# A change to a kernel

A Trainium2 kernel in raw Bass. Each change is traced through the code before it is run; then its result is given, and at the end why.

## The inputs

From the reference program:

~~~python
kernel_name = 'mk_conv_seq_d2_conv_nchw384_r2_5b8438'
~~~

The reference program's inputs, by name, type and shape:

~~~text
x: float32 [16, 192, 56, 56]
L0_conv_pw_w: float32 [192, 192]
L0_conv_pw_g: float32 [192]
L0_conv_pw_b: float32 [192]
L0_conv_pw_m: float32 [192]
L0_conv_pw_v: float32 [192]
L0_conv_dwk_w: float32 [192, 1, 13, 13]
L0_conv_dwk_g: float32 [192]
L0_conv_dwk_b: float32 [192]
L0_conv_dwk_m: float32 [192]
L0_conv_dwk_v: float32 [192]
L0_conv_dw1_w: float32 [192]
L0_conv_dw1_g: float32 [192]
L0_conv_dw1_b: float32 [192]
L0_conv_dw1_m: float32 [192]
L0_conv_dw1_v: float32 [192]
L1_conv_ln1_g: float32 [192]
L1_conv_ln1_b: float32 [192]
L1_conv_ln2_g: float32 [192]
L1_conv_ln2_b: float32 [192]
L1_conv_gamma1: float32 [192]
L1_conv_gamma2: float32 [192]
L1_conv_att_alpha: float32 [4]
L1_conv_att_w1: float32 [192, 1, 1, 1]
L1_conv_att_w3: float32 [192, 1, 3, 3]
L1_conv_att_w5: float32 [192, 1, 5, 5]
L1_conv_att_wk: float32 [192, 192]
L1_conv_att_wv: float32 [192, 192]
L1_conv_att_wr: float32 [192, 192]
L1_conv_att_wo: float32 [192, 192]
L1_conv_sp_decay: float32 [2, 192]
L1_conv_sp_first: float32 [2, 192]
L1_conv_ffn_alpha: float32 [4]
L1_conv_ffn_w1: float32 [192, 1, 1, 1]
L1_conv_ffn_w3: float32 [192, 1, 3, 3]
L1_conv_ffn_w5: float32 [192, 1, 5, 5]
L1_conv_ffn_wk: float32 [768, 192]
L1_conv_ffn_wv: float32 [192, 768]
L1_conv_ffn_wr: float32 [192, 192]
~~~

## The kernel

This version passes the check below. Parts that the changes do not touch are left out, as marked.

~~~python
from contextlib import ExitStack
import concourse.bass as bass
from concourse import mybir
F32 = mybir.dt.float32
F32R = mybir.dt.float32r
ALU = mybir.AluOpType
ACT = mybir.ActivationFunctionType
AX_X = mybir.AxisListType.X
C = 192
W = 56
HW = W * W
CT = 96
KT = C // CT
HID = 4 * C
HT = HID // 128
G = 8
NG = C // G
PJ = W // 2
K13, K5, K3 = 13, 5, 3
PITCH = 62
PXC = 2 * W
PXP = PITCH + W
JC = 4
NCH = PJ // JC
TC = JC * PXC
NQ = NCH
UNITS = 2 * NQ
ROWS_AT = [3, 5, 6, 8, 9, 11, 12]
RESIDUAL_AT = [5, 7, 8, 10, 11, 12, 13]
RING = 4
QT = HW // NQ
QW = W // NQ
LN_EPS = 1e-5
BN_EPS = 1e-5
NEG = -1e30
VEC = ["pw_v", "dwk_v", "dw1_v", "pw_g", "dwk_g", "dw1_g", "pw_b", "dwk_b", "dw1_b",
       "pw_m", "dwk_m", "dw1_m", "dw1_w", "ln1_g", "ln1_b", "ln2_g", "ln2_b", "gamma1", "gamma2",
       "dec0", "dec1", "first0", "first1"]
NV = len(VEC)
V = {n: i for i, n in enumerate(VEC)}
def band(k):
    dmax = (k // 2 + 1) // 2
    centre = 2 * PITCH * dmax + PXP - 1
    return dmax, centre, 2 * centre + 2, 2 * PITCH * 2 * dmax + PXP
def free(ap, pattern, offset=0):
    return bass.AP(ap.tensor, ap.offset + offset, [list(ap.ap[0])] + pattern)
def dram(t, offset, pattern):
    return bass.AP(t.tensor, offset, pattern)
def taps_view(ap, k, centre):
    return free(ap, [[PITCH, k], [1, k]], centre - (k // 2) * (PITCH + 1))
def rounded(ap):
    return ap.bitcast(F32R)
def split_matmul(pe, bank, w, x, start, stop):
    (w_hi, w_lo), (x_hi, x_lo) = ([rounded(p) for p in t] for t in (w, x))
    pe.matmul(bank, w_hi, x_hi, start=start, stop=False)
    pe.matmul(bank, w_hi, x_lo, start=False, stop=False)
    return pe.matmul(bank, w_lo, x_hi, start=False, stop=stop)
class Mem:
    def __init__(self, nc, ctx):
        self.nc, self.ctx = nc, ctx
    def sb(self, name, shape, dt=F32):
        return self.ctx.enter_context(self.nc.sbuf_tensor(name, shape, dt))
    def ps(self, name, shape=(128, 512)):
        return self.ctx.enter_context(self.nc.psum_tensor(name, list(shape), F32))
    def sem(self, name):
        return self.ctx.enter_context(self.nc.semaphore(name))
def pair_batch(t, B, b, offset=None):
    row = B * G * PJ
    return dram(t, b * G * PJ if offset is None else offset, [[row, PXC], [PXC * row, NG], [1, G * PJ]])
def pair_group(t, B, g):
    row = B * G * PJ
    return dram(t, g * PXC * row, [[row, PXC], [1, row]])
def copy_pairs(eng, to, of, signal):
    for r in range(2):
        tile, rest = slice(r * PITCH, r * PITCH + W), r * W
        part = []
        for ap in (to, of):
            dims = [list(d) for d in ap.ap]
            if dims[0][1] == PXP:
                part.append(ap[tile])
            else:
                part.append(bass.AP(ap.tensor, ap.offset + rest * dims[0][0], [[dims[0][0], W]] + dims[1:]))
        eng.dma_start(part[0], part[1]).then_inc(signal, 16)
def by_group(t):
    return t[:, :, :].rearrange("p (g c) j -> p g (c j)", g=NG)
def prepare(nc, ins, keep, wpw, shift_pw, f13_d, f5a_d, f5f_d, sa_d, sf_d, bias_d):
    with ExitStack() as ctx:
        m = Mem(nc, ctx)
        bcv = m.sb("bcv", [128, NV, C])
        colv = m.sb("colv", [CT, KT, NV])
        alph = m.sb("alph", [CT, 8])
        dwk = m.sb("dwk", [CT, KT, K13 * K13])
        w5 = m.sb("w5", [CT, 2, KT, K5 * K5])
        w3 = m.sb("w3", [CT, 2, KT, K3 * K3])
        w1 = m.sb("w1", [CT, 2, KT])
        _, c13, l13, _ = band(K13)
        _, c5, l5, _ = band(K5)
        f13 = m.sb("f13", [CT, KT, l13])
        f5 = m.sb("f5", [CT, 2, KT, l5])
        n5 = band(K5)[3]
        run = m.sb("f5_running", [CT, 2, KT, 1 + l5])
        box = m.sb("f5_box", [CT, l5])
        edge = m.sb("f5_edge", [CT, 2, KT, n5])
        sd = m.sb("sd", [128, 3, C])
        sc = m.sb("sc", [128, 3, C])
        sh = m.sb("sh", [128, 3, C])
        cd = m.sb("cd", [CT, KT, 3])
        cs = m.sb("cs", [CT, KT, 3])
        c1 = m.sb("c1", [CT, KT])
        uw = m.sb("uw", [128, 2, 2])
        rates = m.sb("rates", [128, 2, 4])
# ... lines 112 to 114 left out
        step = m.sem("prep_steps")
# ... lines 116 to 145 left out
        def _(dve):
# ... lines 147 to 157 left out
            dve.scalar_tensor_tensor(uw[:, :, :], rates[:, :, 2:4], 1.0 / HW,
                                     keep.decay[:, :, :], ALU.mult, ALU.add).then_inc(var_ready, 1)
# ... lines 160 to 176 left out
            for k in range(KT):
                link(dve.tensor_scalar(taps_view(f13[:, k, :], K13, c13),
                                       dwk[:, k, :].rearrange("p (a b) -> p a b", a=K13),
                                       cs[:, k, 1:2], None, ALU.mult))
                mid = f13[:, k, c13:c13 + 1]
                link(dve.tensor_add(mid, mid, c1[:, k:k + 1]))
            for s in range(2):
                a = [alph[:, 4 * s + n:4 * s + n + 1] for n in range(4)]
                for k in range(KT):
                    link(dve.tensor_scalar(taps_view(f5[:, s, k, :], K5, c5),
                                           w5[:, s, k, :].rearrange("p (a b) -> p a b", a=K5),
                                           a[3], None, ALU.mult))
                    inner = taps_view(f5[:, s, k, :], K3, c5)
                    link(dve.scalar_tensor_tensor(inner, w3[:, s, k, :].rearrange("p (a b) -> p a b", a=K3),
                                                  a[2], inner, ALU.mult, ALU.add))
                    mid = f5[:, s, k, c5:c5 + 1]
                    link(dve.scalar_tensor_tensor(mid, w1[:, s, k:k + 1], a[1], mid, ALU.mult, ALU.add))
                    link(dve.tensor_add(mid, mid, a[0]))
            link(dve.memset(run[:, :, :, 0:1], 0.0))
            for s in range(2):
                gain, bias = V[f"ln{s + 1}_g"], V[f"ln{s + 1}_b"]
                for k in range(KT):
# ... lines 199 to 204 left out
                    link(dve.tensor_scalar(edge[:, s, k, :], edge[:, s, k, :], colv[:, k, bias:bias + 1], None, ALU.mult))
                    link(dve.tensor_scalar(taps, taps, colv[:, k, gain:gain + 1], None, ALU.mult))
# ... lines 207 to 287 left out
def depthwise(nc, B, name, src, parts, k, f_d, dst, bias_d, stats, flipped=False):
# ... lines 289 to 291 left out
    with ExitStack() as ctx:
# ... lines 293 to 313 left out
        part = [m.sb(f"{name}_part{n}", [PXP, B, PJ]) for n in range(2)]
# ... lines 315 to 322 left out
        def channel(i, n):
            group = n // G
            return group % 2, n % G, i * (2 * G) + (n + 1), i + (group // 2 + 1)
# ... lines 326 to 331 left out
        def _(sp):
            def place(g):
                return [g * (PXC * B * G * PJ), g * G, g * (G * length)]
            def load_input(at, u):
                whole = raw[u][:, :, :, :].rearrange("p b c j -> p (b c j)")
                group = dram(src, at[0], [[B * G * PJ, PXC], [1, B * G * PJ]])
                if parts == PXC:
                    sp.dma_start(whole[0:PXC], group).then_inc(in_loaded[u], 16)
                else:
                    copy_pairs(sp, whole, group, in_loaded[u])
# ... lines 342 to 393 left out
        def _(dve):
# ... lines 395 to 403 left out
            with dve.Fori(0, NG // 2) as i:
                for u in range(2):
                    dve.wait_ge(ps_free, i * (2 * G) + (G * (u + 2)))
                    dve.wait_ge(summed, i * 4 + (2 * u + 2))
                    dve.tensor_reduce(part[0][:, :, :], by_pixel(out[u]), AX_X, ALU.add).then_inc(reduced, 1)
                    dve.wait_ge(reduced, i * 4 + (2 * u + 1))
                    dve.tensor_add(s1[:, :], s1[:, :], flat(part[0])).then_inc(summed, 1)
                    dve.tensor_mul(sq[:, :, :, :], out[u][:, :, :, :], out[u][:, :, :, :]).then_inc(out_read, 1)
                    dve.wait_ge(out_read, i * 2 + (u + 3))
                    dve.tensor_reduce(part[1][:, :, :], by_pixel(sq), AX_X, ALU.add).then_inc(reduced, 1)
                    dve.wait_ge(reduced, i * 4 + (2 * u + 2))
                    dve.tensor_add(s2[:, :], s2[:, :], flat(part[1])).then_inc(summed, 1)
# ... lines 416 to 454 left out
def omni(nc, B, name, src, f_d, s_d, dst, rs, ms):
# ... lines 456 to 458 left out
    with ExitStack() as ctx:
# ... lines 460 to 485 left out
        H = G // 2
# ... lines 487 to 489 left out
        def channel(i, n):
            group = n // G
            return group % 2, n % G, i * (2 * G) + (n + 1), i + (group // 2 + 1)
        @block.sync
        def _(sp):
            def place(g):
                return [g * (PXC * B * G * PJ), g * (G * length), g * (G * cols)]
            def load_input(at, u):
                whole = raw[u][:, :, :, :].rearrange("p b c j -> p (b c j)")
                group = dram(src, at[0], [[B * G * PJ, PXC], [1, B * G * PJ]])
                copy_pairs(sp, whole, group, in_loaded[u])
# ... lines 501 to 546 left out
        def _(dve):
# ... lines 548 to 555 left out
            def scale(i, g, half):
                u, _, number, loads = channel(i, g * G)
                part = slice(half * H, (half + 1) * H)
                if half == 0:
                    dve.wait_ge(in_loaded[u], loads * IN_LOADS)
                    dve.wait_ge(conv_done, number + (G - 1))
                dve.tensor_mul(by_image(z[u][:, part]), raw[u][:, :, part, :], free(rs_ps, [[PJ, B], [0, H], [1, PJ]])
                               ).then_inc(scaled, 1)
            def centre_(i, g, half):
                v = z[g % 2][:, half * H:(half + 1) * H].rearrange("p c j b -> p c (j b)")
                dve.wait_ge(scaled, i * 4 + (2 * g + half + 1))
# ... lines 567 to 579 left out
            for step in (scale, centre_):
                for half in range(2):
                    step(0, 0, half)
# ... lines 583 to 621 left out
def norm_scales(nc, name, s1, s2, minus_one, s1_d=None, s2_d=None, kept_d=None):
    with ExitStack() as ctx:
# ... lines 624 to 631 left out
        step = m.sem(f"{name}_steps")
# ... lines 633 to 646 left out
        def _(dve):
# ... lines 648 to 655 left out
            dve.scalar_tensor_tensor(s2[:, :], s2[:, :], 1.0 / C, t[:, :], ALU.mult, ALU.subtract
# ... lines 657 to 672 left out
def turned(bank, rows):
    return free(bank[0:rows, :], [[PXC, JC], [-1, PXC]], PXC - 1)
def by_pixel(ap):
    return ap.rearrange("p (j r w) -> p j r w", j=JC, r=2)
def attention(nc, B, keep, mix_d, y_d, sy_d, tok_d, s1_d, s2_d):
    LOW, END = 128, C - 128
    TILES = 3 * (B // 2)
    XR = NCH + 2
    CY = C + 1
    with ExitStack() as ctx:
# ... lines 683 to 686 left out
        x_low = m.sb("mixT_low", [LOW, XR, TC])
        x_end = m.sb("mixT_ends", [2 * END, NCH, TC])
        kS = m.sb("k_all", [128, 2, HW])
        vS = m.sb("v_all", [128, 2, HW])
        rS = m.sb("r_all", [128, 4, HW])
# ... lines 692 to 701 left out
        sr_done = m.sem("receptance_ready")
        g_done = m.sem("wkv_gated")
# ... lines 704 to 731 left out
        wkv_done = m.sem("wkv_divided")
        block = ctx.enter_context(nc.Block())
        def need(eng, sem, value):
            if value > 0:
                eng.wait_ge(sem, value)
        columns_at = [p for p in range(UNITS) if p not in ROWS_AT]
        class Unit:
            def __init__(self, n, step, rows, q, position):
                self.n, self.step, self.rows, self.q, self.position = n, step, rows, q, position
                self.tile = step if rows else step - 1
                self.slot, self.way = n % RING, 0 if rows else 1
                part = 1 if self.tile % 3 == 1 else 0
                self.bonus = keep.bonus[:, part, self.way:self.way + 1]
                self.decay = keep.decay[:, part, self.way:self.way + 1]
                self.decay_ps = decay_ps[:, 2 * part + self.way:2 * part + self.way + 1]
            def count(self, before=0):
                return self.n + 1 - before
        steps, line = [], []
        for step in range(TILES + 1):
            if step == 0:
                places = [(True, q, NQ + q) for q in range(NQ)]
            elif step == TILES:
                places = [(False, q, q) for q in range(NQ)]
            else:
                places = [(True, ROWS_AT.index(p), p) if p in ROWS_AT else (False, columns_at.index(p), p)
                          for p in range(UNITS)]
            steps.append([Unit(len(line) + a, step, *place) for a, place in enumerate(places)])
            line += steps[-1]
        unit_of = {(unit.tile, unit.rows, unit.q): unit for unit in line}
# ... lines 761 to 766 left out
        for step in range(TILES):
            for t in range(-2, NCH):
# ... lines 769 to 771 left out
                if t + 2 < NCH:
                    for half in range(turns(step)):
                        entry["turn", step, t + 2, half] = len(entry)
        def bank(e):
            return zu_ps[e % 2]
        def low_slot(image, t):
            return (NCH * image + t) % XR
        def finished(step):
            pair, kind = divmod(step - 3, 3)
            return 2 * pair + kind if step >= 3 and kind < 2 else None
        def group_at(step, position):
            if step == TILES:
                return position - 1 if position > 0 else None
            return RESIDUAL_AT.index(position) if position in RESIDUAL_AT else None
        def part_of(t, unit):
            if unit.rows:
                return t[:, unit.tile % 2, unit.q * QT:(unit.q + 1) * QT].rearrange("p (a b) -> p a b", b=W)
            by_column = t[:, unit.tile % 2, :].rearrange("p (r w) -> p w r", r=W)
            return by_column[:, unit.q * QW:(unit.q + 1) * QW, :]
        def grid(t):
            return t[:, 0:QT].rearrange("p (a b) -> p a b", b=W)
        @block.sync
        def _(sp):
            row = B * G * PJ
            LG, EG = LOW // G, END // G
            def groups(t, b, first, count):
                return dram(t, b * G * PJ + first * PXC * row, [[row, PXC], [PXC * row, count], [1, G * PJ]])
            def in_groups(t, count):
                return t.rearrange("p (g c) j -> p g (c j)", g=count)
            def load_low(image):
                sp.dma_start(in_groups(X0[:, :, :], LG), groups(mix_d, image, 0, LG)).then_inc(x_loaded, 16)
            def load_ends(pair):
                for n in range(2):
                    sp.dma_start(in_groups(X2[:, n * END:(n + 1) * END, :], EG), groups(mix_d, 2 * pair + n, LG, EG)
                                 ).then_inc(ends_loaded, 16)
            def load_y(image):
                sp.dma_start(in_groups(Y[:, 0:C, :], NG), groups(y_d, image, 0, NG)).then_inc(y_loaded, 16)
                sp.dma_start(Y[:, C, :], dram(sy_d, image * PJ, [[B * PJ, PXC], [1, PJ]])).then_inc(y_loaded, 16)
            def store(image):
                sp.wait_ge(sq_done, PJ * (image + 1))
                sp.dma_start(groups(tok_d, image, 0, NG), in_groups(Y[:, 0:C, :], NG)).then_inc(stored, 16)
                for d, t in ((s1_d, Y[:, C, :]), (s2_d, s2[:, :])):
                    sp.dma_start(dram(d, image * PJ, [[B * PJ, PXC], [1, PJ]]), t).then_inc(stored, 16)
                sp.wait_ge(stored, 48 * (image + 1))
                if image + 1 < B:
                    load_y(image + 1)
            load_low(0)
            load_ends(0)
            load_y(0)
            for step in range(TILES + 2):
                pair, kind = divmod(step, 3)
                if step < TILES and kind < 2 and 2 * pair + kind + 1 < B:
                    sp.wait_ge(bank_ready, entry["turn", step, NCH - 1, turns(step) - 1] + 1)
                    load_low(2 * pair + kind + 1)
                    if kind == 0 and 2 * pair + 2 < B:
                        load_ends(pair + 1)
                if finished(step) is not None:
                    store(finished(step))
        @block.tensor
        def _(pe):
            def turn(step, t):
                for half in range(turns(step)):
                    e = entry["turn", step, t, half]
                    need(pe, bank_read, e - 1)
                    for jj in range(JC):
                        tr = pe.transpose(bank(e)[:, jj * PXC:(jj + 1) * PXC], (X0, X2)[half][:, :, JC * t + jj],
                                          keep.ident[0:PXC, 0:PXC])
                    tr.then_inc(bank_ready, 1)
            def project(step, t):
                pair, kind = divmod(step, 3)
                low = [x_low[:, low_slot(2 * pair + n, t), :] for n in range(2)]
                for o in range(3):
                    e = entry["project", step, t, o]
                    need(pe, bank_read, e - 1)
                    to = bank(e)
                    if kind == 1:
                        for n in range(2):
                            pe.matmul(to[n * END:(n + 1) * END, 0:TC], keep.w_low[:, o, LOW:C], low[n],
                                      start=True, stop=False)
                    else:
                        pe.matmul(to[:, 0:TC], keep.w_low[:, o, 0:LOW], low[kind // 2], start=True, stop=False)
                    part = (0, 2, 1)[kind]
                    pe.matmul(to[:, 0:TC], keep.w_end[:, o, part * 128:(part + 1) * 128], x_end[:, t, :],
                              start=False, stop=True).then_inc(bank_ready, 1)
            def project_out(image, group):
                pair, n = divmod(image, 2)
                att = [rS[:, tile % 4, :] for tile in (3 * pair + 2 * n, 3 * pair + 1)]
                if group == 0:
                    pe.wait_ge(g_done, 3 * pair + 2 + n)
                for jp in (2 * group, 2 * group + 1):
                    need(pe, tok_done, image * (PJ // 2) + jp - 1)
                    for q in range(2):
                        j = 2 * jp + q
                        to = o_ps[jp % 2][0:PXC, q * CY:(q + 1) * CY]
                        pe.matmul(to, att[0][:, PXC * j:PXC * (j + 1)], keep.wo[:, 0, :], start=True, stop=False)
                        mm = pe.matmul(to, att[1][:, PXC * j:PXC * (j + 1)], keep.wo[:, 1 + n, :],
                                       start=False, stop=True)
                    mm.then_inc(out_ps_ready, 1)
            for step in range(TILES + 2):
                done = finished(step)
                if step < TILES:
                    pair, kind = divmod(step, 3)
                    if kind < 2:
                        pe.wait_ge(x_loaded, 16 * (2 * pair + kind + 1))
                    if kind == 0:
                        pe.wait_ge(ends_loaded, 32 * (pair + 1))
                    for t in range(2):
                        turn(step, t)
                    for t in range(NCH):
                        project(step, t)
                        if t + 2 < NCH:
                            turn(step, t + 2)
                        if t > 1 and done is not None:
                            project_out(done, t - 2)
                    if done is not None:
                        project_out(done, NCH - 2)
                        project_out(done, NCH - 1)
                elif done is not None:
                    for group in range(NCH):
                        project_out(done, group)
        @block.scalar
        def _(act):
            def mix(step, t, half):
                if t >= NCH or half >= turns(step):
                    return
                e = entry["turn", step, t, half]
                pair, kind = divmod(step, 3)
                to = (x_low[:, low_slot(2 * pair + kind, t), :], x_end[:, t, :])[half]
                act.wait_ge(bank_ready, e + 1)
                act.activation(to, turned(bank(e), 128), ACT.Copy).then_inc(bank_read, 1)
            def evacuate(step, t, o):
                if t == 0 and o == 0:
                    need(act, g_done, step - 1)
                e = entry["project", step, t, o]
                act.wait_ge(bank_ready, e + 1)
                to = (kS[:, step % 2, :], vS[:, step % 2, :], rS[:, step % 4, :])[o]
                act.activation(to[:, TC * t:TC * (t + 1)], bank(e)[:, 0:TC], ACT.Copy).then_inc(bank_read, 1)
            def receptance(step):
                act.wait_ge(bank_read, entry["project", step, NCH - 1, 2] + 1)
                act.activation(rS[:, step % 4, :], rS[:, step % 4, :], ACT.Sigmoid).then_inc(sr_done, 1)
                act.preload_act_table_set("natural_log_exp_and_others")
            def input_factor(unit):
                act.wait_ge(e_arg, unit.count())
                act.activation(E[unit.slot][:, :], E[unit.slot][:, :], ACT.Exp).then_inc(e_exp, 1)
            def decay_factor(unit):
                act.wait_ge(a_arg, unit.count())
                need(act, p_done, unit.count(2))
                act.activation(A[unit.slot % 2][:, 0:QT], AX[unit.slot % 2][:, :], ACT.Exp, bias=unit.decay
                               ).then_inc(a_exp, 1)
            def log(unit):
                e = E[unit.slot][:, :]
                act.wait_ge(d_done, unit.count())
                act.activation(e, e, ACT.Ln).then_inc(ln_done, 1)
            def invert(unit):
                e = E[unit.slot][:, :]
                act.wait_ge(ln_done, unit.count())
                act.activation(e, e, ACT.Exp, scale=-1.0).then_inc(rec_done, 1)
            def column_k(unit):
                if unit is None or unit.rows:
                    return
                if unit.q == 0:
                    act.wait_ge(bank_read, entry["project", unit.tile, NCH - 1, 0] + 1)
                need(act, wkv_done, unit.count(RING))
                act.activation(grid(E[unit.slot]), part_of(kS, unit), ACT.Copy).then_inc(kt_done, 1)
            def squares(image, group):
                for j in range(JC * group, JC * (group + 1)):
                    act.wait_ge(tok_done, image * (PJ // 2) + j // 2 + 1)
                    need(act, sq_done, image * PJ + j)
                    act.activation(junk[:, :], Y[:, 0:C, j], ACT.Square, accum_out=s2[:, j:j + 1]
                                   ).then_inc(sq_done, 1)
            for step in range(TILES + 1):
                done = finished(step)
                rows = step < TILES
                if rows:
                    for half in range(2):
                        mix(step, 0, half)
                if step == 0:
                    for half in range(2):
                        mix(step, 1, half)
                    for t in range(2):
                        for o in range(3):
                            evacuate(step, t, o)
                        for half in range(2):
                            mix(step, t + 2, half)
                    input_factor(line[0])
                    decay_factor(line[0])
                for unit in steps[step]:
                    after, second = near(unit, 1), near(unit, 2)
                    t = second.q if second is not None and second.rows and second.step == step else None
                    column_k(second)
                    if t is not None:
                        evacuate(step, t, 0)
                    if after is not None:
                        input_factor(after)
                    if t is not None:
                        evacuate(step, t, 1)
                    if after is not None:
                        decay_factor(after)
                    if t is not None:
                        evacuate(step, t, 2)
                    log(unit)
                    if t is not None:
                        mix(step, t + 2, 0)
                    invert(unit)
                    if t is not None:
                        mix(step, t + 2, 1)
                    if rows and step and unit.position == 0:
                        for half in range(2):
                            mix(step, 1, half)
                    if rows and unit.position == UNITS - 3:
                        receptance(step)
                    if done is not None:
                        group = group_at(step, unit.position - 1)
                        if group is not None:
                            squares(done, group)
                if done is not None:
                    if step == TILES:
                        squares(done, NCH - 2)
                    squares(done, NCH - 1)
            for group in range(NCH):
                squares(B - 1, group)
        @block.gpsimd
        def _(pool):
            def exponents(unit):
                need(pool, wkv_done, unit.count(RING))
                pool.wait_ge(o_done, unit.count())
                o, e = O[unit.slot], E[unit.slot]
                k = kS[:, unit.tile % 2, unit.q * QT:(unit.q + 1) * QT] if unit.rows else e[:, :]
                pool.tensor_tensor(e[:, :], k, o[:, 1:1 + QT], ALU.subtract).then_inc(e_arg, 1)
                pool.wait_ge(carry_done, unit.count())
                need(pool, a_exp, unit.count(2))
                pool.tensor_tensor(AX[unit.slot % 2][:, :], o[:, 0:QT], o[:, 1:1 + QT], ALU.subtract
                                   ).then_inc(a_arg, 1)
            def weigh(unit):
                if unit.rows:
                    pool.wait_ge(bank_read, entry["project", unit.tile, unit.q, 1] + 1)
                    need(pool, wkv_done, unit.count(2))
                else:
                    pool.wait_ge(wkv_done, max(unit.count(2), unit_of[unit.tile, True, NQ - 1].count()))
                pool.wait_ge(e_exp, unit.count())
                pool.tensor_tensor(grid(EV[unit.slot % 2]), grid(E[unit.slot]), part_of(vS, unit), ALU.mult
                                   ).then_inc(ev_done, 1)
            def divide(unit):
                pool.wait_ge(n_done, unit.count())
                pool.wait_ge(rec_done, unit.count())
                pool.tensor_tensor(part_of(vS, unit), grid(EV[unit.slot % 2]), grid(E[unit.slot]), ALU.mult
                                   ).then_inc(wkv_done, 1)
            exponents(line[0])
            for unit in line:
                before, after = near(unit, -1), near(unit, 1)
                at_once = unit.step == 1 and unit.position == 0
                if at_once:
                    divide(before)
                weigh(unit)
                if after is not None:
                    exponents(after)
                if before is not None and not at_once:
                    divide(before)
            divide(line[-1])
        @block.vector
        def _(dve):
            dve.tensor_copy(decay_ps, keep.decay[:, :, :].rearrange("p k n -> p (k n)")).then_inc(decay_kept, 1)
            dve.wait_ge(decay_kept, 1)
            def run_max(unit):
                if unit.rows:
                    dve.wait_ge(bank_read, entry["project", unit.tile, unit.q, 0] + 1)
                    k = kS[:, unit.tile % 2, unit.q * QT:(unit.q + 1) * QT]
                else:
                    dve.wait_ge(kt_done, unit.tile * NQ + unit.q + 1)
                    k = E[unit.slot][:, :]
                o = O[unit.slot]
                if unit.q == 0:
                    dve.memset(o[:, 0:1], NEG).then_inc(carry_done, 1)
                    start = NEG
                else:
                    former = unit_of[unit.tile, unit.rows, unit.q - 1]
                    dve.wait_ge(o_done, former.count())
                    start = O[former.slot][:, QT:QT + 1]
                    dve.tensor_copy(o[:, 0:1], start).then_inc(carry_done, 1)
                dve.tensor_tensor_scan(o[:, 1:1 + QT], free(unit.decay_ps, [[0, QT]]), k, start,
                                       ALU.add, ALU.max).then_inc(o_done, 1)
            def scan(unit, n, state, added):
                start = last[unit_of[unit.tile, unit.rows, unit.q - 1].slot][:, n:n + 1] if unit.q else 0.0
                return dve.tensor_tensor_scan(state, A[unit.slot % 2][:, 0:QT], added[:, :], start,
                                              ALU.mult, ALU.add)
            def sums(unit):
                dve.wait_ge(e_exp, unit.count())
                dve.wait_ge(a_exp, unit.count())
                need(dve, kept, unit.count(1))
                need(dve, d_done, unit.count(1))
                scan(unit, 0, Q, E[unit.slot]).then_inc(q_done, 1)
                dve.wait_ge(ev_done, unit.count())
                need(dve, n_done, unit.count(1))
                scan(unit, 1, P, EV[unit.slot % 2]).then_inc(p_done, 1)
            def outputs(unit):
                e, ev = E[unit.slot][:, :], EV[unit.slot % 2][:, :]
                dve.wait_ge(q_done, unit.count())
                dve.scalar_tensor_tensor(e, e, unit.bonus, Q, ALU.mult, ALU.add
                                         ).then_inc(d_done, 1)
                dve.wait_ge(p_done, unit.count())
                dve.scalar_tensor_tensor(ev, ev, unit.bonus, P, ALU.mult, ALU.add
                                         ).then_inc(n_done, 1)
                dve.tensor_copy(last[unit.slot][:, :], PQ[:, :, QT - 1]).then_inc(kept, 1)
            def gate(tile):
                r = rS[:, tile % 4, :]
                dve.wait_ge(sr_done, tile + 1)
                dve.wait_ge(wkv_done, unit_of[tile, False, NQ - 1].count())
                dve.tensor_tensor(r, vS[:, tile % 2, :], r, ALU.mult).then_inc(g_done, 1)
            def add_residual(image, group):
                if group == 0:
                    dve.wait_ge(y_loaded, 32 * (image + 1))
                for jp in (2 * group, 2 * group + 1):
                    dve.wait_ge(out_ps_ready, image * (PJ // 2) + jp + 1)
                    y = Y[:, :, 2 * jp:2 * jp + 2]
                    dve.tensor_tensor(y, o_ps[jp % 2][0:PXC, 0:2 * CY].rearrange("p (q c) -> p c q", q=2), y, ALU.add
                                      ).then_inc(tok_done, 1)
            for n in range(2):
                run_max(line[n])
            for step in range(TILES + 1):
                done = finished(step)
                for unit in steps[step]:
                    if unit.position == 1 and step > 1:
                        gate(step - 2)
                    sums(unit)
                    outputs(unit)
                    if near(unit, 2) is not None:
                        run_max(near(unit, 2))
                    if done is not None:
                        group = group_at(step, unit.position)
                        if group is not None:
                            add_residual(done, group)
            add_residual(B - 2, NCH - 1)
            gate(TILES - 1)
            for group in range(NCH):
                add_residual(B - 1, group)
def feed_forward(nc, B, ins, keep, mix_d, tok_d, out):
    C0, C1 = 128, C - 128
    with ExitStack() as ctx:
        m = Mem(nc, ctx)
        X = [m.sb(f"ffn_mix{u}", [PXC, C, PJ]) for u in range(2)]
        T = [m.sb(f"ffn_tok{u}", [PXC, C, PJ]) for u in range(2)]
        wk = [m.sb(f"ffn_wk{n}", [128, HID]) for n in range(2)]
        wr = [m.sb(f"ffn_wr{n}", [128, C]) for n in range(2)]
        wv = m.sb("ffn_wv", [128, HT, C])
        gam = m.sb("gamma2", [128, C])
        wk_hi = [m.sb(f"ffn_wk{n}_high", [128, HID]) for n in range(2)]
        wk_lo = [m.sb(f"ffn_wk{n}_rest", [128, HID]) for n in range(2)]
        WIDE = C + C
        wr_parts = [m.sb(f"ffn_wr{n}_parts", [128, WIDE]) for n in range(2)]
        wv_parts = m.sb("ffn_wv_parts", [128, HT, WIDE])
        HI, LO, HI_LO, HI1 = slice(0, C0), slice(2 * C1 + C0, WIDE), slice(C0, 2 * C1 + C0), slice(C0, C)
        x0 = [[m.sb(f"ffn_mixT{u}_part{n}", [C0, TC]) for n in range(2)] for u in range(2)]
        x1 = [m.sb(f"ffn_mixT{u}_end", [2 * C1, TC]) for u in range(2)]
        kk = [[m.sb(f"hidden{u}_part{n}", [128, HT, TC]) for n in range(2)] for u in range(2)]
        KW = 3
        whole = [m.sb(f"hidden_whole{u}", [128, TC]) for u in range(KW)]
        sg = [[m.sb(f"ffn_gate{u}_{c}", [(C0, C1)[c], TC]) for c in range(2)] for u in range(2)]
        gv = [m.sb(f"gated{c}", [(C0, C1)[c], TC]) for c in range(2)]
        res = [[m.sb(f"result{u}_{c}", [(C0, C1)[c], TC]) for c in range(2)] for u in range(2)]
        r_rest = m.sb("ffn_r_rest", [C1, TC])
        v_rest = m.sb("ffn_out_rest", [C1, TC])
        z_ps = [m.ps(f"f_mixT_ps{i}") for i in range(2)]
        t_ps = [m.ps(f"f_tokT_ps{i}") for i in range(2)]
        h_ps = [m.ps(f"f_hid_ps{i}") for i in range(2)]
        v_ps = [m.ps(f"f_out_ps{i}") for i in range(2)]
        w_loaded = m.sem("ffn_weights_loaded")
        w_folded = m.sem("ffn_gamma_folded")
        w_high = m.sem("ffn_weights_high")
        w_split = m.sem("ffn_weights_split")
        xh_ready = m.sem("ffn_mixT_high")
        xl_ready = m.sem("ffn_mixT_split")
        kh_ready = m.sem("ffn_hidden_high")
        kl_ready = m.sem("ffn_hidden_split")
        x_loaded = [m.sem(f"ffn_mix_loaded{u}") for u in range(2)]
        t_loaded = [m.sem(f"ffn_tok_loaded{u}") for u in range(2)]
        zt_ready = m.sem("ffn_mixT_in_psum")
        r_ready = m.sem("ffn_r_in_psum")
        r_end_ready = m.sem("ffn_r_end_in_psum")
        r_rest_ready = m.sem("ffn_r_rest_copied")
        r_summed = m.sem("ffn_r_rest_added")
        h_ready = m.sem("ffn_hidden_in_psum")
        g_ready = m.sem("ffn_gate_ready")
        relu_done = m.sem("ffn_hidden_clipped")
        kk_ready = m.sem("ffn_hidden_squared")
        tt_ready = m.sem("ffn_tokT_in_psum")
        v_ready = m.sem("ffn_out_in_psum")
        v_rest_ready = m.sem("ffn_out_rest_copied")
        v_summed = m.sem("ffn_out_rest_added")
        gv_done = m.sem("ffn_out_gated")
        res_done = m.sem("result_ready")
        stored = [m.sem(f"result_stored{u}") for u in range(2)]
        block = ctx.enter_context(nc.Block())
        CH = 2 * NCH
        W_LOADS = 128
        def hidden_bank(n, h):
            return h_ps[((HT + 1) * n + 1 + h) % 2]
        def r_bank(n):
            return h_ps[(HT + 1) * n % 2]
        @block.tensor
        def _(pe):
            pe.wait_ge(w_split, 8)
            def turn(i, n, src, banks, free_sem, ready):
                u, t = n // NCH % 2, n % NCH
                pe.wait_ge(free_sem, i * (CH * 2) + (2 * n + 2))
                for c in range(2):
                    rows, part = ((C0, slice(0, C0)), (C1, slice(C0, C)))[c]
                    for jj in range(JC):
                        tr = pe.transpose(banks[c][0:rows, jj * PXC:(jj + 1) * PXC],
                                          src[u][:, part, JC * t + jj], keep.ident[0:PXC, 0:PXC])
                    tr.then_inc(ready, 1)
            def product(bank, w, x, start, stop=False):
                return pe.matmul(bank, rounded(w), rounded(x), start=start, stop=stop)
            def of_input(n, bank, w0_hi, w0_lo, w1_hi, w1_lo):
                hi, lo = x0[n % 2]
                end = x1[n % 2]
                product(bank, w0_hi, hi[:, :], True)
# ... lines 1188 to 1191 left out
            def images(i, last):
                for n in range(CH):
                    pe.wait_ge(xl_ready, i * (CH * 2) + (2 * n + 4))
                    pe.wait_ge(relu_done, i * (CH * HT) + (HT * n - 1 + HT))
                    of_input(n, r_bank(n)[0:C0, 0:TC], wr_parts[0][:, HI], wr_parts[0][:, LO],
                             wr_parts[1][:, HI], wr_parts[1][:, LO]).then_inc(r_ready, 1)
                    pe.wait_ge(gv_done, i * (CH * 2) + (2 * n - 1 + 4))
                    bank = v_ps[1][:, 0:TC]
# ... lines 1200 to 1203 left out
                    for h in range(HT):
# ... lines 1205 to 1208 left out
                        part = slice(h * 128, (h + 1) * 128)
                        of_input(n, hidden_bank(n, h)[:, 0:TC], wk_hi[0][:, part], wk_lo[0][:, part],
                                 wk_hi[1][:, part], wk_lo[1][:, part]).then_inc(h_ready, 1)
                    if n + 1 < CH or not last:
                        if (n + 1) % NCH == 0:
                            pe.wait_ge(x_loaded[(n + 1) // NCH % 2], i * 16 + (16 if n + 1 < CH else 32))
                        turn(i, n + 1, X, z_ps, xl_ready, zt_ready)
                    if n % NCH == 0:
                        pe.wait_ge(t_loaded[n // NCH], i * 16 + 16)
# ... lines 1218 to 1228 left out
                    first = v_ps[0][0:C0, 0:TC]
# ... lines 1230 to 1240 left out
        def _(act):
# ... lines 1242 to 1255 left out
            def images(i, last):
                for n in range(CH):
                    act.wait_ge(gv_done, i * (CH * 2) + (2 * n + 2))
                    act.wait_ge(r_ready, i * CH + (n + 1))
                    act.activation(sg[n % 2][0][:, :], r_bank(n)[0:C0, 0:TC], ACT.Sigmoid).then_inc(g_ready, 1)
                    act.wait_ge(r_end_ready, i * CH + (n + 1))
                    act.activation(r_rest[:, :], v_ps[1][C1:2 * C1, 0:TC], ACT.Copy).then_inc(r_rest_ready, 1)
                    act.wait_ge(r_summed, i * CH + (n + 1))
                    act.activation(sg[n % 2][1][:, :], v_ps[1][0:C1, 0:TC], ACT.Sigmoid).then_inc(g_ready, 1)
# ... lines 1265 to 1275 left out
                    act.activation(v_rest[:, :], v_ps[1][C1:2 * C1, 0:TC], ACT.Copy).then_inc(v_rest_ready, 1)
# ... lines 1277 to 1281 left out
        def _(pool):
            pool.wait_ge(w_high, 2)
            for n, rows in ((0, C0), (1, C1)):
                pool.tensor_tensor(rounded(wk_lo[n][0:rows, :]), wk[n][0:rows, :], wk_hi[n][0:rows, :], ALU.subtract
                                   ).then_inc(w_split, 1)
            pool.wait_ge(w_high, 4)
            for n, rows in ((0, C0), (1, C1)):
                w, p = wr[n], wr_parts[n]
                pool.tensor_tensor(rounded(p[0:rows, C:C + C1]), w[0:rows, C0:C], p[0:rows, C0:C], ALU.subtract)
                pool.tensor_tensor(rounded(p[0:rows, LO]), w[0:rows, 0:C0], p[0:rows, 0:C0], ALU.subtract
# ... lines 1292 to 1307 left out
        def _(dve):
# ... lines 1309 to 1331 left out
            def images(i, last):
                for n in range(CH):
                    end = v_ps[1][0:C1, 0:TC]
                    dve.wait_ge(r_rest_ready, i * CH + (n + 1))
                    dve.tensor_add(end, end, r_rest[:, :]).then_inc(r_summed, 1)
                    for h in range(HT):
                        dve.wait_ge(kl_ready, i * (CH * HT) + (HT * n + h + 1))
                        dve.wait_ge(h_ready, i * (CH * HT) + (HT * n + h + 1))
                        dve.tensor_scalar_max(whole[h % KW][:, :], hidden_bank(n, h)[:, 0:TC], 0.0
# ... lines 1341 to 1346 left out
                    for done, c, bank in ((0, 1, end), (1, 0, v_ps[0][0:C0, 0:TC])):
# ... lines 1348 to 1351 left out
                        dve.wait_ge(stored[n % 2], i * (32 * NCH) + 32 * (n // 2 + 1))
                        dve.wait_ge(gv_done, i * (CH * 2) + (2 * n + done + 1 + 4))
                        dve.wait_ge(tt_ready, i * (CH * 2) + (2 * n + 2))
                        dve.tensor_tensor(res[n % 2][c][:, :], gv[c][:, :], t_ps[c][0:(C0, C1)[c], 0:TC], ALU.add
# ... lines 1356 to 1361 left out
        def _(sp):
            for n, rows in ((0, (0, C0)), (1, (0, C1)), (1, (C1, 128))):
                for dst, src in ((wk[n], ins["ffn_wkt"]), (wr[n], ins["ffn_wrt"])):
                    sp.dma_start(dst[rows[0]:rows[1], :], src[n * C0:n * C0 + rows[1] - rows[0], :]
# ... lines 1366 to 1371 left out
            def images(i, reload):
                for n in range(CH):
                    u, t = n // NCH, n % NCH
                    at = [i * (2 * C * HW) + (u * C * HW + t * TC + c * C0 * HW) for c in range(2)]
# ... lines 1376 to 1378 left out
                    for c in range(2):
                        sp.dma_start(dram(out, at[c], [[HW, (C0, C1)[c]], [1, TC]]), res[n % 2][c][:, :]
                                     ).then_inc(stored[n % 2], 16)
                    if t == NCH - 1 and reload:
# ... lines 1383 to 1388 left out
            for u in range(2):
                sp.wait_ge(stored[u], 32 * (NCH * (B // 2) + 1))
# ... lines 1391 to 1437 left out
def layout(inputs):
# ... lines 1439 to 1452 left out
    low, end = slice(0, 128), slice(128, C)
# ... lines 1454 to 1489 left out
~~~

## The check

Each version is built for the chip and then run in the instruction-level simulator with its race detector on. The run must end, and the outputs must be finite and agree with the reference within bounds. A version can fail by a data race, a semaphore race, a deadlock, NaN or inf, wrong values, a read of memory that it has not written, or a refusal by the build. The simulator fills memory that was never written with NaN and refuses most reads of bytes that still belong to an earlier tile. The race detector takes semaphore waits and drains, with what follows from them, as order. Queue order serves between TensorE's matmuls and transposes, except in the row-tile case below; on another engine it does not order a compute instruction's write after an earlier compute instruction's read, whatever the distance. It also counts as data races, when nothing orders them, two engines on one PSUM bank and 32-partition quadrant, reads included; two matmuls from different row tiles of one tiling mode into one bank and quadrant; and two Pool instructions in which different Q7 cores both read or both write the same 16 partitions, the cores being counted from each operand's start partition. A wait on an engine's compute instruction covers its earlier compute instructions. Most reads of SBUF or PSUM bytes last written under another tensor's name are refused, padding included.

## Change 1, to the kernel above

~~~diff
--- before.py
+++ after.py
@@ -856,8 +856,7 @@
             def project_out(image, group):
                 pair, n = divmod(image, 2)
                 att = [rS[:, tile % 4, :] for tile in (3 * pair + 2 * n, 3 * pair + 1)]
-                if group == 0:
-                    pe.wait_ge(g_done, 3 * pair + 2 + n)
+                pe.wait_ge(g_done, (3 * pair + 1 + n) * NCH + group + 1)
                 for jp in (2 * group, 2 * group + 1):
                     need(pe, tok_done, image * (PJ // 2) + jp - 1)
                     for q in range(2):
@@ -900,8 +899,8 @@
                 act.wait_ge(bank_ready, e + 1)
                 act.activation(to, turned(bank(e), 128), ACT.Copy).then_inc(bank_read, 1)
             def evacuate(step, t, o):
-                if t == 0 and o == 0:
-                    need(act, g_done, step - 1)
+                if o == 1:
+                    need(act, g_done, (step - 2) * NCH + t + 1)
                 e = entry["project", step, t, o]
                 act.wait_ge(bank_ready, e + 1)
                 to = (kS[:, step % 2, :], vS[:, step % 2, :], rS[:, step % 4, :])[o]
@@ -1016,6 +1015,12 @@
                 pool.wait_ge(rec_done, unit.count())
                 pool.tensor_tensor(part_of(vS, unit), grid(EV[unit.slot % 2]), grid(E[unit.slot]), ALU.mult
                                    ).then_inc(wkv_done, 1)
+            def gate(tile, t):
+                part = slice(t * TC, (t + 1) * TC)
+                r = rS[:, tile % 4, part]
+                pool.wait_ge(sr_done, tile + 1)
+                pool.wait_ge(wkv_done, unit_of[tile, False, NQ - 1].count())
+                pool.tensor_tensor(r, vS[:, tile % 2, part], r, ALU.mult).then_inc(g_done, 1)
             exponents(line[0])
             for unit in line:
                 before, after = near(unit, -1), near(unit, 1)
@@ -1027,7 +1032,12 @@
                     exponents(after)
                 if before is not None and not at_once:
                     divide(before)
+                if unit.step > 1 and 1 <= unit.position <= NCH:
+                    gate(unit.step - 2, unit.position - 1)
+            gate(TILES - 2, NCH - 1)
             divide(line[-1])
+            for t in range(NCH):
+                gate(TILES - 1, t)
         @block.vector
         def _(dve):
             dve.tensor_copy(decay_ps, keep.decay[:, :, :].rearrange("p k n -> p (k n)")).then_inc(decay_kept, 1)
@@ -1072,11 +1082,6 @@
                 dve.scalar_tensor_tensor(ev, ev, unit.bonus, P, ALU.mult, ALU.add
                                          ).then_inc(n_done, 1)
                 dve.tensor_copy(last[unit.slot][:, :], PQ[:, :, QT - 1]).then_inc(kept, 1)
-            def gate(tile):
-                r = rS[:, tile % 4, :]
-                dve.wait_ge(sr_done, tile + 1)
-                dve.wait_ge(wkv_done, unit_of[tile, False, NQ - 1].count())
-                dve.tensor_tensor(r, vS[:, tile % 2, :], r, ALU.mult).then_inc(g_done, 1)
             def add_residual(image, group):
                 if group == 0:
                     dve.wait_ge(y_loaded, 32 * (image + 1))
@@ -1090,8 +1095,6 @@
             for step in range(TILES + 1):
                 done = finished(step)
                 for unit in steps[step]:
-                    if unit.position == 1 and step > 1:
-                        gate(step - 2)
                     sums(unit)
                     outputs(unit)
                     if near(unit, 2) is not None:
@@ -1101,7 +1104,6 @@
                         if group is not None:
                             add_residual(done, group)
             add_residual(B - 2, NCH - 1)
-            gate(TILES - 1)
             for group in range(NCH):
                 add_residual(B - 1, group)
 def feed_forward(nc, B, ins, keep, mix_d, tok_d, out):
~~~

### Trace

1. Hunks in order.
- `project_out`: the once-per-image wait on `g_done` becomes one per group, `(3 * pair + 1 + n) * NCH + group + 1`; it guards PE reads of `rS`.
- `evacuate`: the wait on `g_done` moves from `t == 0 and o == 0` (before `kS`) to each `o == 1` (before `vS`), value `(step - 2) * NCH + t + 1`.
- Pool: a new `gate(tile, t)` works on 448 columns of `rS` and `vS` and increments `g_done`.
- Pool loop: gates at positions 1..7 of steps above 1, `gate(TILES - 2, NCH - 1)` after the loop, then seven for the last tile.
- DVE: `gate` and its two calls are removed, with their waits on `sr_done` and `wkv_done`.

2. Numbers. `PJ` = 28, `NCH` = 7, `TC` = 448, `QT` = 448, `HW` = 3136 = 7·448, so the seven parts cover a tile exactly. `columns_at` = [0,1,2,4,7,10,13]. `TILES` = 3·(B//2), with step `TILES` holding positions 0..6.

3. Is the `g_done` numbering tile-major? For an inner step s, positions 1..7 issue parts 0..6 of tile s−2, which are increments 7(s−2)+1 to 7(s−2)+7. At step `TILES`, positions 1..6 issue parts 0..5 of tile `TILES`−2; the line after the loop issues part 6. Then `gate(TILES - 1, t)` follows for t = 0..6. Tile 0 starts at step 2. Pool alone increments `g_done`, so a value names one prefix of the parts.

4. Do PE's values match? Image 2p reads tiles 3p and 3p+1, and waits for 7(3p+1)+group+1, which is part `group` of tile 3p+1; tile 3p is wholly earlier. Image 2p+1 reads 3p+2 and 3p+1 and waits for part `group` of tile 3p+2. The reads are j = 4·group..4·group+3, columns 448·group to 448·group+447, exactly that part. Matched.

5. New operands. `pool.tensor_tensor(r, vS[:, tile % 2, part], r, ALU.mult)` has fp32 SBUF operands on 128 partitions starting at 0. The Trainium skill's GPSIMD page bars only PSUM, and gives core k its own 16 partitions; all operands start at 0, so no two cores meet on a partition group. `vS` was last written by Pool's own `divide`, and `pool.wait_ge(wkv_done, unit_of[tile, False, NQ - 1].count())` covers that. `rS` was last written by the Sigmoid, covered by `sr_done` at `tile + 1`. Both hazards are closed by semaphores rather than queue order.

6. `vS` overwrite. `evacuate(step, t, 1)` overwrites slot `step % 2` at part t. Its wait reaches gate(step−2, t), which itself followed the wait for every `wkv_done` of that tile. That covers all `weigh` reads, `divide` writes and the gate's read. For steps 0 and 1 the value is at most 0 and the slots are fresh.

7. `kS` lost its explicit guard: can `evacuate(step, 0, 0)` overwrite `kS` before tile step−2 has been read? Take step 2. Row q=0 is position 3, so this evacuation runs at ACT position 1. ACT has by then run `input_factor` for step 2 position 1 (as `after` of position 0), with `act.wait_ge(e_arg, unit.count())`. That Pool instruction follows `exponents` of step 1 position 13, tile 0's last column unit, which waited `o_done`. Its `run_max` waited `kt_done`, the increment of the last `column_k`. The chain covers ACT's own earlier reads of `kS`, DVE's row scans and Pool's row subtractions. The same chain holds for later steps, and later t only come afterwards.

8. `rS` overwrite. `evacuate(step, t, 2)` reuses the slot of tile step−4. PE reads of that tile finish by step−1: tile 3p in step 3p+3, tile 3p+1 in step 3p+4, tile 3p+2 in step 3p+4. ACT waits `bank_ready` for a project of the current step, which PE issues after those `project_out` calls; a wait on an engine's compute instruction covers its earlier compute instructions. The gate of that tile preceded those reads.

9. Cycle at ACT position 1? ACT waits gate(step−2, 0), issued at the end of Pool iteration 1. Pool first needs `e_exp` of position 1 (ACT position 0), `o_done` of position 2 (DVE iteration 0, with `column_k` from ACT position 0), `a_exp` of position 0, and `n_done` and `rec_done` of position 0 (ACT's `invert` there). All precede ACT position 1's wait. `sr_done` came in step−2 at position 11. No cycle.

10. Later parts. ACT evacuates t = 0..6 at positions [1,3,4,6,7,9,10]; Pool gates them at [1,2,3,4,5,6,7]. Middle case t=2: ACT at position 4 needs Pool iteration 3, which needs `rec_done` of position 2, `e_exp` of position 3 (ACT position 2) and `run_max` of position 4 (DVE iteration 2). Last case t=6: ACT 10, Pool 7. Pool's needs at iteration p come from ACT and DVE at p−1 or before, so the slack only grows.

11. PE blocking. `project_out(done, g)` comes after `project(step, g + 2)`, and needs Pool iteration g+1, which needs rows up to position g+2. For g=4 that is position 6, rows 0..2, and projects through 6 are already issued. DVE's `add_residual` for g=0 sits at position 5, while gate 0 needs DVE only through iteration 0.

12. Tight tail: in step `TILES`, DVE at position p waits in `add_residual(p-1)` for `out_ps_ready`, hence for gate(TILES−2, p−1), at the end of Pool iteration p. Does Pool iteration p need DVE beyond that point? It needs `run_max` of p+1 and `outputs` of p−1, both from DVE iteration p−1. ACT's `squares` at p use group p−2, already produced at DVE position p−1. The part-6 gate comes after iteration 6 and before `divide(line[-1])`, while `add_residual(B - 2, NCH - 1)` comes after DVE's loop. The final gates need only `divide(line[-1])`, and `project_out(B-1)` follows. It terminates.

13. DVE's removed waits. Did `wkv_done` or `sr_done` order another DVE write? `run_max` of unit n+2 writes the `O` slot of n−2, whose Pool reads precede `e_exp` and `a_exp` of n, waited in `sums(n)`. `outputs` writes `E` and `EV` after `e_exp` and `ev_done`. `P`, `Q` and `last` have their own `kept`, `d_done` and `n_done`. Nothing relied on the gate. `Y` is governed by `y_loaded` and `out_ps_ready`.

14. Weighing. The semaphore declarations are printed in part and `near` and `entry` are left out; nothing printed gives `g_done` another incrementer. Arithmetic is the same elementwise product. The riskiest new access is the `kS` overwrite without a `g_done` guard; `act.wait_ge(e_arg, unit.count())` closes it through `o_done` and `kt_done`. The forecast is that the version passes.

Verdict before the run: it passes the check (chance of passing: 90 in 100).

### Result

The version passed the check. It also gave the right result on a Trainium2 chip.

## Why change 1 passed

A near version deadlocked:

~~~text
DeadlockException: Deadlock detected!
simulate(): machine quiescent with 43 timeline(s) still parked — deadlock:
  core 0 I-12880: parked on SemWait { wait: SyncWait { sync_type: semaphore, id: 169, ant_name: Some("input_factor_ready"), wait_mode: sem_ge_imm, wait_value: Some(23), wait_reg: None }, receive_overhead_ns: 35 }
  core 0 I-17173: parked on SemWait { wait: SyncWait { sync_type: semaphore, id: 154, ant_name: Some("projection_evacuated"), wait_mode: sem_ge_imm, wait_value: Some(64), wait_reg: None }, receive_overhead_ns: 7 }
[cut]
~~~

From that version to this one (the hunks that bear on the fault; 4 others are left out):

~~~diff
--- before.py
+++ after.py
@@ -26,5 +26,5 @@
 NQ = NCH
 UNITS = 2 * NQ
-ROWS_AT = [2, 4, 6, 8, 10, 11, 12]
+ROWS_AT = [3, 5, 6, 8, 9, 11, 12]
 RESIDUAL_AT = [5, 7, 8, 10, 11, 12, 13]
 RING = 4
@@ -901,6 +900,6 @@
                 act.activation(to, turned(bank(e), 128), ACT.Copy).then_inc(bank_read, 1)
             def evacuate(step, t, o):
-                if t == 0 and o == 0:
-                    need(act, g_done, step - 1)
+                if o == 1:
+                    need(act, g_done, (step - 2) * NCH + t + 1)
                 e = entry["project", step, t, o]
                 act.wait_ge(bank_ready, e + 1)
@@ -1015,4 +1016,10 @@
                 pool.tensor_tensor(part_of(vS, unit), grid(EV[unit.slot % 2]), grid(E[unit.slot]), ALU.mult
                                    ).then_inc(wkv_done, 1)
+            def gate(tile, t):
+                part = slice(t * TC, (t + 1) * TC)
+                r = rS[:, tile % 4, part]
+                pool.wait_ge(sr_done, tile + 1)
+                pool.wait_ge(wkv_done, unit_of[tile, False, NQ - 1].count())
+                pool.tensor_tensor(r, vS[:, tile % 2, part], r, ALU.mult).then_inc(g_done, 1)
             exponents(line[0])
             for unit in line:
@@ -1026,5 +1033,10 @@
                 if before is not None and not at_once:
                     divide(before)
+                if unit.step > 1 and 1 <= unit.position <= NCH:
+                    gate(unit.step - 2, unit.position - 1)
+            gate(TILES - 2, NCH - 1)
             divide(line[-1])
+            for t in range(NCH):
+                gate(TILES - 1, t)
         @block.vector
         def _(dve):
@@ -1071,9 +1083,4 @@
                                          ).then_inc(n_done, 1)
                 dve.tensor_copy(last[unit.slot][:, :], PQ[:, :, QT - 1]).then_inc(kept, 1)
-            def gate(tile):
-                r = rS[:, tile % 4, :]
-                dve.wait_ge(sr_done, tile + 1)
-                dve.wait_ge(wkv_done, unit_of[tile, False, NQ - 1].count())
-                dve.tensor_tensor(r, vS[:, tile % 2, :], r, ALU.mult).then_inc(g_done, 1)
             def add_residual(image, group):
                 if group == 0:
@@ -1089,6 +1096,4 @@
                 done = finished(step)
                 for unit in steps[step]:
-                    if unit.position == 1 and step > 1:
-                        gate(step - 2)
                     sums(unit)
                     outputs(unit)
~~~

The easiest place to break is the first row evacuation of an inner step: the scalar engine waits there for a gate that itself needs scalar-engine work. The code's rule is that every scalar-engine count the gate needs, itself or through the work ahead of it on its engine, must be issued before that wait.

The near version breaks it at step 2. `ROWS_AT` starts at 2, so at position 0 `evacuate(2, 0, 0)` meets `need(act, g_done, step - 1)`, value 1, ahead of `input_factor(after)`. The vector engine's `gate(0)` waits at position 1, behind position 0's `run_max(near(unit, 2))`, which needs that evacuation. The message fits: 23 is the input factor of unit 22, step 2 position 1, likely Pool's `weigh`. With 35 entries in step 0 and 28 in step 1, 64 is that first evacuation, likely wanted by `run_max`; the tensor engine's third projection wants 64 too. The scalar engine's own wait is cut from the message.

Here `ROWS_AT[0]` is 3. The `vS` wait falls at position 1, after position 0's `invert` and after `input_factor(after)`, so Pool's iteration 1 can finish and issue part 0. The kernel before the change was already protected by the 3: its gate preceded the `run_max` for position 3. By the code, a 2 would still stall the new gate, through `divide` waiting for `rec_done`; not run.

The trace in hindsight. The forecast was right. Step 9 decided it, listing what Pool's iteration 1 needs and finding each item ahead of the scalar engine's position 1; step 10 carried that through the remaining parts. Step 12 is false in "The final gates need only `divide(line[-1])`": each also waits `sr_done` at `tile + 1`, which is `TILES`, given in the step before the last, so the conclusion stands. Step 14 names the `kS` overwrite as the riskiest access; its closure holds, but the near run failed on the kind of cycle that step 9 looks for. The pass settles the doubt over `near` and `entry`, on which steps 7 to 13 lean, for the checked schedule.

To carry over. When a gate or its wait moves between engines in a software pipeline, list every count that the gate and the work ahead of it on its engine need, directly or through other engines, and check that each one issued by the waiting engine stands ahead of the wait in that engine's order, starting at the first position where the wait occurs.
